# A change to a kernel

A Trainium2 kernel in raw Bass. Each change is traced through the code before it is run; then its result is given, and at the end why.

## The inputs

From the reference program:

~~~python
kernel_name = 'mk_macaron_d1_jaxref_r8_c8e35f'
_drawn_inputs = setup_inputs
def setup_inputs(seed: int=0):
    np.random.seed(seed)
    _w = jnp.asarray
    def _L0_attn_setup():
        import jax, jax.numpy as jnp
        import numpy as np
        DIM = 128
        def _circ_conv(x, key):
            D = x.shape[-1]
            return jnp.fft.irfft(jnp.fft.rfft(x, axis=-1) * jnp.fft.rfft(key), n=D, axis=-1)
        def _circ_corr(x, key):
            D = x.shape[-1]
            return jnp.fft.irfft(jnp.fft.rfft(x, axis=-1) * jnp.conj(jnp.fft.rfft(key)), n=D, axis=-1)
        key = jax.random.key(seed)
        k0, k1, k2 = jax.random.split(key, 3)
        B, T, D = (4, 256, DIM)
        x = jax.random.normal(k0, (B, T, D), dtype=jnp.float32)
        bind_key = jax.random.normal(k1, (D,), dtype=jnp.float32) * 0.02
        unbind_key = jax.random.normal(k2, (D,), dtype=jnp.float32) * 0.02
        gate = jnp.ones((1,), dtype=jnp.float32)
        decay = jnp.asarray(0.9, dtype=jnp.float32)
        return {'x': x, 'bind_key': bind_key, 'unbind_key': unbind_key, 'gate': gate, 'decay': decay}
    _L0_attn_in = _L0_attn_setup()
    def _L0_ffn_setup():
        import jax, jax.numpy as jnp
        import numpy as np
        B, T, C, H, E = (1, 32, 128, 256, 8)
        STD = 0.02
        key = jax.random.key(seed)
        ks = jax.random.split(key, 8)
        f32 = jnp.float32
        return {'x': jax.random.normal(ks[0], (B, T, C), f32), 'up': jax.random.normal(ks[1], (E, H, C), f32) * STD, 'gate': jax.random.normal(ks[2], (E, H, C), f32) * STD, 'down': jax.random.normal(ks[3], (E, C, H), f32) * STD, 'router': jax.random.normal(ks[4], (E, C), f32) * STD, 'w_up_s': jax.random.normal(ks[5], (H, C), f32) * STD, 'w_gate_s': jax.random.normal(ks[6], (H, C), f32) * STD, 'w_down_s': jax.random.normal(ks[7], (C, H), f32) * STD}
    _L0_ffn_in = _L0_ffn_setup()
    _d = {'L0_attn_x': _L0_attn_in['x'], 'L0_attn_bind_key': _L0_attn_in['bind_key'], 'L0_attn_unbind_key': _L0_attn_in['unbind_key'], 'L0_attn_gate': _L0_attn_in['gate'], 'L0_attn_decay': _L0_attn_in['decay'], 'L0_ffn_up': _L0_ffn_in['up'], 'L0_ffn_gate': _L0_ffn_in['gate'], 'L0_ffn_down': _L0_ffn_in['down'], 'L0_ffn_router': _L0_ffn_in['router'], 'L0_ffn_w_up_s': _L0_ffn_in['w_up_s'], 'L0_ffn_w_gate_s': _L0_ffn_in['w_gate_s'], 'L0_ffn_w_down_s': _L0_ffn_in['w_down_s']}
    _x0 = _d['L0_attn_x']
    _d['L0_attn_x'] = jax.random.normal(jax.random.fold_in(jax.random.key(seed), 1), (16, 256, 128), dtype=_x0.dtype)
    del _x0
    return _d
def setup_inputs(seed=0):
    import zlib
    import numpy as np
    out = dict(_drawn_inputs(seed))
    spreads = {}
    factors = {'L0_ffn_up': 8.0,
     'L0_ffn_gate': 8.0,
     'L0_ffn_down': 8.0,
     'L0_ffn_router': 8.0,
     'L0_ffn_w_up_s': 8.0,
     'L0_ffn_w_gate_s': 8.0,
     'L0_ffn_w_down_s': 8.0}
    for name, (base, spread) in spreads.items():
        noise = np.random.default_rng([zlib.crc32(name.encode()), seed]).standard_normal(out[name].shape)
        drawn = base * np.exp(spread * noise) if base else spread * noise
        out[name] = jnp.asarray(drawn.astype(out[name].dtype))
    for name, factor in factors.items():
        out[name] = (out[name] * factor).astype(out[name].dtype)
    return out
~~~

## The kernel

This version passes the check below. Parts that the changes do not touch are left out, as marked.

~~~python
from contextlib import ExitStack
import concourse.bass as bass
from concourse import mybir
ALU = mybir.AluOpType
ACT = mybir.ActivationFunctionType
AX = mybir.AxisListType
F32 = mybir.dt.float32
BF16 = mybir.dt.bfloat16
I32 = mybir.dt.int32
P = 128
C = 128
E = 8
SHARED = E
H = 256
HH = H // P
B, T = 16, 256
N = B * T
NT = N // P
TPG = 4
G = NT // TPG
GC = TPG * P
ROW = C + 4
CAP = N + P
# ... lines 24 to 30 stand in the diff
PAIRS = BU // 2
DUMP = N + E * P
EPS = 1e-05
# ... lines 34 to 42 stand in the diff
    return not isinstance(j, int) or j * BU + s + 3 < NBL
def with_blocks(eng, step):
    for s in range(BU):
        step(0, s)
    with eng.Fori(1, NB // BU) as j:
        for s in range(BU):
            step(j, s)
    for b in range(NB // BU * BU, NB):
        step(b // BU, b % BU, more=b + 1 < NB)
def build(nc, x_in, gu_in, dn_in, router_in, bind_in, unbind_in, gate_in, decay_in, out):
    x_dram = x_in.rearrange("b t c -> (b t) c").rearrange("(i p) c -> p i c", p=P)
    out_dram = out.rearrange("b t c -> (b t) c").rearrange("(i p) c -> p i c", p=P)
    dispatched = nc.dram_tensor("dispatched", [E * CAP, ROW], F32, kind="Internal")
    returned = nc.dram_tensor("returned", [DUMP * (E + 1), C], F32, kind="Internal")
    returned_tiles = returned[0:N, :].rearrange("(i p) c -> p i c", p=P)
    with ExitStack() as ctx:
        def sb(name, shape, dt=F32):
            return ctx.enter_context(nc.sbuf_tensor(name, shape, dt))
        def sem(name):
            return ctx.enter_context(nc.semaphore(name))
        gu = sb("gu", [P, E + 1, 2 * H])
        dn = sb("dn", [P, E + 1, HH, C])
        routerT = sb("routerT", [P, E])
        ident = sb("ident", [P, P])
        before = sb("before", [P, P], BF16)
        ones = sb("ones", [P, P], BF16)
        region = sb("region", [P, E], BF16)
        prefer = sb("prefer", [P, TPG * E])
# ... lines 71 to 76 stand in the diff
        pads = sb("pads", [P, E, ROW])
        hank_b = sb("hank_b", [P, P])
        hank_u = sb("hank_u", [P, P])
        mix = sb("mix", [P, C])
        gate = sb("gate", [P, 1])
        decay = sb("decay", [P, 2])
        keep = sb("keep", [P, GC])
        xres = sb("xres", [P, NT, C])
        xn = sb("xn", [P, NT, ROW])
        xa = sb("xa", [P, 2 * TPG, C])
        back = sb("back", [P, NT, C])
        xnT = sb("xnT", [P, 2, GC])
        scanned = sb("scanned", [P, 2, GC])
        st = {k: sb("st_" + k, [P, TPG, 6]) for k in "fa"}
# ... lines 91 to 93 left out
        scale = {k: sb("scale_" + k, [P, NT]) for k in "fa"}
# ... lines 95 to 105 left out
        blk = sb("blk", [P, E])
        blk_upto = sb("blk_upto", [P, E, E])
        blk_end = sb("blk_end", [P, E])
        last_blk = sb("last_blk", [P, 1])
        real_blk = sb("real_blk", [P, NBL])
        past = sb("past", [P, NBL, E])
# ... lines 112 to 118 stand in the diff
        tab_exp = sb("tab_exp", [P, LOADS + 1], I32)
        tab_row = sb("tab_row", [P, NBL], I32)
        sg = sb("sg", [P, HH, GC])
        hs = sb("hs", [P, 2, HH, GC])
        xs = sb("xs", [P, BU, ROW])
# ... lines 124 to 127 left out
        wgu = sb("wgu", [P, WR, 2 * H])
        wdn = sb("wdn", [P, WR, HH * C])
        ey = sb("ey", [P, BU, C])
        bank = [ctx.enter_context(nc.psum_tensor(f"bank{i}", [P, GC], F32)) for i in range(8)]
        tp = {"f": bank[0], "a": bank[1]}
        rt = bank[2]
        o_ps = bank[3]
# ... lines 135 to 137 left out
        table_const = sem("table_const")
        const_chain = sem("const_chain")
        x_in = [sem(f"x_in{i}") for i in range(len(X_LOADS))]
        small_in = sem("small_in")
        shared_in, experts_in = sem("shared_in"), sem("experts_in")
        tanh_done, setup, mix_raw = sem("tanh_done"), sem("setup"), sem("mix_raw")
        bn_done = {k: sem("bn_done_" + k) for k in "fa"}
        stats = {k: sem("stats_" + k) for k in "fa"}
        rstd_done = {k: sem("rstd_done_" + k) for k in "fa"}
        normed = {k: sem("normed_" + k) for k in "fa"}
        turned = {k: sem("turned_" + k) for k in "fa"}
# ... lines 149 to 156 left out
        down_done, half_done = sem("down_done"), sem("half_done")
        totals, tabs, pads_at = sem("totals"), sem("tabs"), sem("pads_at")
        table_ready, pad_sent = sem("table_ready"), sem("pad_sent")
        back_in = [sem(f"back_in{k}") for k in range(G)]
        x1_done, scan_done, mixed = sem("x1_done"), sem("scan_done"), sem("mixed")
# ... lines 162 to 166 left out
        blk_wgu, blk_wdn = sem("blk_wgu"), sem("blk_wdn")
        blk_gu, blk_silu, blk_mul = sem("blk_gu"), sem("blk_silu"), sem("blk_mul")
# ... lines 169 to 175 left out
        def tile(buf, i):
            return buf[:, bass.ds(i, 1), :].rearrange("p a c -> p (a c)")
        def by_tile(ap):
            return ap.rearrange("p (t e) -> p t e", t=TPG)
        def valid(k):
            return 0 <= k < G
        def is_int(j):
            return isinstance(j, int)
        def steps(body, lag, ahead):
            for k in range(-ahead, G + lag):
                body(k)
        def expert_of(digits, b):
            return digits >> 3 * ((b - FETCH) % BU) & E - 1
        def load_digits(eng, i):
            return eng.value_load(tab_exp[0:1, bass.ds(i, 1)], min_val=0, max_val=E ** BU - 1)
        def send_pads(eng, experts):
            for e in experts:
                row = eng.value_load(pad_row[0:1, e:e + 1], min_val=0, max_val=E * CAP - P)
                eng.dma_start(dispatched[bass.ds(row, P), :], pads[:, e, :]).then_inc(pad_sent, 16)
        def stand(eng):
            eng.nop(nofuse=True)
        def wait_pos(eng, s, value):
            if not (isinstance(value, int) and value <= 0):
                eng.wait_ge(s, value)
        @block.sync
        def _(sp):
            def load_x(i):
                lo, hi = X_LOADS[i]
                sp.dma_start(xres[:, lo * TPG:hi * TPG, :], x_dram[:, lo * TPG:hi * TPG, :]).then_inc(x_in[i], 16)
            load_x(0)
            load_x(1)
            sp.dma_start(routerT[:], router_in).then_inc(small_in, 16)
            sp.dma_start(gu[:, SHARED, :], gu_in[:, SHARED, :]).then_inc(shared_in, 16)
            sp.dma_start(dn[:, SHARED, :, :], dn_in[:, SHARED, :, :]).then_inc(shared_in, 16)
            load_x(2)
            for key, hank in ((bind_in, hank_b), (unbind_in, hank_u)):
                windows = bass.AP(key.tensor, 0, [[1, P], [1, P]])
                sp.dma_start(hank[:], windows).then_inc(small_in, 16)
            sp.dma_start(gate[:], gate_in.partition_broadcast(P)).then_inc(small_in, 16)
            sp.dma_start(decay[:, 0:1], decay_in.partition_broadcast(P)).then_inc(small_in, 16)
            load_x(3)
            sp.dma_start(gu[:, 0:E, :], gu_in[:, 0:E, :]).then_inc(experts_in, 16)
            sp.dma_start(dn[:, 0:E, :, :], dn_in[:, 0:E, :, :]).then_inc(experts_in, 16)
            def load_block(f, j, s):
                b = j * BU + s
                wait_pos(sp, blk_turn, f * (NBL // 2) + (j - 1) * PAIRS + s // 2 + 1)
                stand(sp)
                first_use = isinstance(j, int) and j == 0
                wait_pos(sp, blk_tok, f * NB if first_use else f * NB + b - BU + 1)
                stand(sp)
                row = sp.value_load(tab_row[0:1, bass.ds(b, 1)], min_val=0, max_val=E * CAP - P)
                sp.dma_start(xs[:, s, :], dispatched[bass.ds(row, P), :]).then_inc(blk_in[s], 16)
            sp.wait_ge(table_const, N_TABLE_CONST)
            for f in range(2):
                sp.wait_ge(pads_at, f + 1)
                send_pads(sp, range(0, PADS_SP))
                sp.wait_ge(table_ready, f + 1)
# ... lines 233 to 241 left out
                for k in range(G):
                    sp.dma_start(tiles(back, k), returned_tiles[:, k * TPG:(k + 1) * TPG, :]).then_inc(back_in[k], 16)
            sp.wait_ge(stored, 16 * G)
        @block.gpsimd
        def _(pool):
            chained = [0]
            small = dict(allow_small_or_imprecise_dtypes=True)
            def chain(ins):
                chained[0] += 1
                ins.then_inc(const_chain, 1)
                pool.wait_ge(const_chain, chained[0])
            chain(nc.gpsimd.memset(ident[:], 0.0))
            nc.gpsimd.affine_select(out=ident[:], in_=ident[:], compare_op=ALU.not_equal, fill=1.0, base=0,
                                    pattern=[[-1, P]], channel_multiplier=1).then_inc(const_made, 1)
# ... lines 256 to 258 left out
            nc.gpsimd.iota(xn[:, :, C:C + 1].bitcast(I32), [[P, NT], [0, 1]], base=0, channel_multiplier=1,
                           **small).then_inc(const_made, 1)
            last_row = pool.to_reg(E * CAP - 1)
            last_back = pool.to_reg(DUMP * (E + 1) - 1)
            def rstd(kind, n, k):
                s = rstd_done[kind]
                pool.wait_ge(stats[kind], n + 1)
                m, sc = tiles(mv[kind], k), cols(scale[kind], k)
                nc.gpsimd.tensor_tensor(var[kind][:], m[:, :, 1], eps[:], ALU.add).then_inc(s, 1)
                pool.wait_ge(s, n * RSTD_STEPS + 1)
                nc.gpsimd.tensor_tensor(sc, var[kind][:], minus_half[:], ALU.pow).then_inc(s, 1)
                pool.wait_ge(s, n * RSTD_STEPS + 2)
                nc.gpsimd.tensor_tensor(mr[kind][:], sc, m[:, :, 0], ALU.mult).then_inc(s, 1)
                if kind == "a":
                    nc.gpsimd.tensor_tensor(cols(scale_more, k), sc, minus_one[:], ALU.subtract)
                pool.wait_ge(s, n * RSTD_STEPS + 3)
                nc.gpsimd.tensor_tensor(cols(shift[kind], k), mr[kind][:], minus_one[:], ALU.mult).then_inc(s, 1)
            def scatter(f, k):
                pool.wait_ge(slotted, f * G + k + 1)
                for i in range(k * TPG, (k + 1) * TPG):
                    nc.gpsimd.indirect_dma_start(
                        dispatched[:, :], bass.IndirectOffsetOnAxis(slot[:, i:i + 1], 0),
                        xn[:, i, :], None, bounds_check=last_row).then_inc(sent, 16)
            def first_ffn(k):
                if valid(k + 2):
                    rstd("f", k + 2, k + 2)
# ... lines 285 to 292 stand in the diff
                    scatter(1, k)
            def experts(f):
                def tokens(j, s):
                    pool.wait_ge(blk_in[s], (f * LOADS + j + 1) * 16)
                    wait_pos(pool, blk_out[s], (f * slot_blocks(s) + j) * 16)
                    nc.gpsimd.tensor_tensor(token[:, s:s + 1], xs[:, s, C:C + 1].bitcast(I32),
                                            to_replica[:, bass.ds(j * BU + s, 1)], ALU.add).then_inc(blk_tok, 1)
                def send(j, s):
                    pool.wait_ge(blk_tok, f * NB + j * BU + s + 1)
                    pool.wait_ge(blk_y, f * NB + j * BU + s + 1)
                    stand(pool)
# ... lines 304 to 306 left out
                def step(j, s, more=True):
# ... lines 308 to 310 left out
                pool.wait_ge(table_ready, f + 1)
                tokens(0, 0)
                with_blocks(pool, step)
            pool.wait_ge(const_made, 4)
            first_ffn(-2)
            nc.gpsimd.memset(xn[:, :, C + 1:ROW], 0.0).then_inc(const_made, 1)
            chain(nc.gpsimd.memset(ones[:], 1.0))
            nc.gpsimd.affine_select(out=before[:], in_=ones[:], compare_op=ALU.is_gt, fill=0.0, base=0,
                                    pattern=[[1, P]], channel_multiplier=-1).then_inc(const_made, 1)
            nc.gpsimd.iota(by_tile(prefer[:]), [[0, TPG], [-1, E]], base=E, channel_multiplier=0,
                           **small).then_inc(const_made, 1)
            nc.gpsimd.iota(region[:], [[CAP // P, E]], base=0, channel_multiplier=0, **small).then_inc(const_made, 1)
            nc.gpsimd.memset(chosen[:, 0, TPG, :], 0.0).then_inc(const_made, 1)
            first_ffn(-1)
# ... lines 325 to 330 stand in the diff
            chain(nc.gpsimd.memset(upto[:], 1.0))
            nc.gpsimd.affine_select(out=upto[:], in_=upto[:], compare_op=ALU.is_ge, fill=0.0, base=0,
                                    pattern=[[1, E], [-1, E]], channel_multiplier=0).then_inc(table_const, 1)
            chain(nc.gpsimd.memset(pads[:], 0.0))
            nc.gpsimd.iota(pads[:, :, C:C + 1].bitcast(I32), [[P, E], [0, 1]], base=N, channel_multiplier=1,
                           **small).then_inc(table_const, 1)
# ... lines 337 to 343 stand in the diff
            def norm(kind, n, k, dst, at):
                act.wait_ge(rstd_done[kind], (n + 1) * RSTD_STEPS)
                for t in range(TPG):
                    i = k * TPG + t
                    last = nc.scalar.activation(dst[:, at * TPG + t, 0:C], xres[:, i, :], ACT.Identity,
                                                bias=shift[kind][:, i:i + 1], scale=scale[kind][:, i:i + 1])
                last.then_inc(normed[kind], 1)
            def add_self(k):
                act.wait_ge(normed["a"], k + 1)
                for i in range(k * TPG, (k + 1) * TPG):
                    last = nc.scalar.activation(xres[:, i, :], xres[:, i, :], ACT.Identity,
                                                bias=shift["a"][:, i:i + 1], scale=scale_more[:, i:i + 1])
                last.then_inc(selfed, 1)
            def evac_rows(n):
                act.wait_ge(turned["f"], n + 1)
                wait_pos(act, gu_done, (n - 1) * HH)
                nc.scalar.activation(xnT[:, n % 2, :], tp["f"][:], ACT.Copy).then_inc(xnT_ready, 1)
            def silu_half(n, h):
                act.wait_ge(gu_done, n * HH + h + 1)
                wait_pos(act, mult_done, (n - 1) * HH + h + 1)
                nc.scalar.activation(sg[:, h, :], g_ps[h][:], ACT.Silu).then_inc(silu_done, 1)
            def front(f, k):
                n = f * G + k
                if valid(k):
                    evac_rows(n)
                if f == 1 and valid(k + 2):
# ... lines 370 to 386 stand in the diff
                    n = j * BU + pair * 2 - 2
                    wait_pos(act, blk_gu, f * NB if isinstance(n, int) and n < 2 else f * NB + n)
                    nc.scalar.activation(xsT[:, pair % 2, :, :],
                                         bank[pair % 2][:, 0:2 * P].rearrange("p (s c) -> p s c", s=2),
                                         ACT.Copy).then_inc(blk_xT, 1)
                def silu(b, r):
                    act.wait_ge(blk_gu, f * NB + b + 1)
                    wait_pos(act, blk_mul, f * NB + b - 1)
                    nc.scalar.activation(eg[:, r, :], bank[4 + r][:, 0:H], ACT.Silu).then_inc(blk_silu, 1)
                def evac_y(j, s):
                    act.wait_ge(blk_dn, f * NB + j * BU + s + 1)
                    wait_pos(act, blk_out[s], 16 * (f * slot_blocks(s) + j))
                    nc.scalar.activation(ey[:, s, :], bank[2 + s % 2][:, 0:C], ACT.Copy).then_inc(blk_y, 1)
                def copy_down(b, r, e):
                    wait_pos(act, blk_dn, f * NB + b - WR + 1)
                    stand(act)
                    nc.scalar.activation(wdn[:, r, :], tile(dn[:].rearrange("p e h c -> p e (h c)"), e),
                                         ACT.Copy).then_inc(blk_wdn, 1)
                def step(j, s, more=True):
                    b = j * BU + s
                    if s == 0:
                        digits[0] = load_digits(act, j + 1)
# ... lines 409 to 414 left out
                    if not is_int(j) or b + FETCH < NB:
                        copy_down(b + FETCH, (s + FETCH) % WR, expert_of(digits[0], s + FETCH))
                    if s % 2 and ahead(j, s):
                        evac_pair(j + (s + 3) // BU, (s + 3) % BU // 2)
                wait_pos(act, blk_dn, f * NB)
                act.wait_ge(experts_in, 16 * 2)
                act.wait_ge(table_ready, f + 1)
                digits = [load_digits(act, 0)]
                for b in range(FETCH):
                    copy_down(b, b, expert_of(digits[0], b))
                evac_pair(0, 0)
# ... lines 426 to 436 stand in the diff
                act.dma_start(out_dram[:, k * TPG:(k + 1) * TPG, :], tiles(xres, k)).then_inc(stored, 16)
        @block.vector
        def _(dve):
# ... lines 440 to 448 stand in the diff
            def add_half(k, what, done):
                nc.vector.scalar_tensor_tensor(out=tiles(xres, k), in0=what, scalar=0.5, in1=tiles(xres, k),
                                               op0=ALU.mult, op1=ALU.add).then_inc(done, 1)
            def add_back(f, k, done):
                dve.wait_ge(back_in[k], 16 * (f + 1))
                add_half(k, tiles(back, k), done)
            def scan(k):
                dve.wait_ge(turned["a"], k + 1)
                wait_pos(dve, mixed, k - 1)
                nc.vector.tensor_tensor_scan(scanned[:, k % 2, :], keep[:], tp["a"][:], 0.0, ALU.mult,
                                             ALU.add).then_inc(scan_done, 1)
            def add_retrieved(k):
                dve.wait_ge(mixed, k + 1)
                dve.wait_ge(selfed, k + 1)
                nc.vector.tensor_tensor(tiles(xres, k), by_tile(o_ps[:]), tiles(xres, k), ALU.add).then_inc(x2_done, 1)
                dve.wait_ge(x2_done, k + 1)
            def mult(n, h):
                dve.wait_ge(silu_done, n * HH + h + 1)
                wait_pos(dve, down_done, n - 1)
                nc.vector.tensor_tensor(hs[:, n % 2, h, :], sg[:, h, :], u_ps[h][:], ALU.mult).then_inc(mult_done, 1)
# ... lines 469 to 483 stand in the diff
                link(nc.vector.tensor_reduce(first[:], cand[:], AX.X, ALU.max))
                link(nc.vector.tensor_tensor(one, pr, first[:].unsqueeze(2).to_broadcast([P, TPG, E]), ALU.is_equal))
# ... lines 486 to 507 stand in the diff
                    add_retrieved(k + 2)
# ... lines 509 to 529 stand in the diff
                if f == 0:
# ... lines 531 to 542 stand in the diff
                link(nc.vector.tensor_copy(blk[:], n_blk[:]))
                link(nc.vector.tensor_tensor(blk_upto[:], upto[:], blk[:].unsqueeze(1).to_broadcast([P, E, E]),
                                             ALU.mult))
                link(nc.vector.tensor_reduce(blk_end[:], blk_upto[:], AX.X, ALU.add))
                link(nc.vector.tensor_scalar(last_blk[:], blk_end[:, E - 1:E], -1.0, None, ALU.add))
# ... lines 548 to 578 stand in the diff
                        digits[0] = load_digits(dve, j + 1)
# ... lines 580 to 608 stand in the diff
        @block.tensor
        def _(pe):
            def turn(kind, n, src, at, free):
                pe.wait_ge(normed[kind], n + 1)
                wait_pos(pe, free, n)
                for t in range(TPG):
                    last = nc.tensor.transpose(tp[kind][:, t * P:(t + 1) * P], src[:, at * TPG + t, 0:C], ident[:])
                last.then_inc(turned[kind], 1)
            def gate_up(n, h):
                pe.wait_ge(xnT_ready, n + 1)
                wait_pos(pe, mult_done, (n - 1) * HH + h + 1)
                for ps, at in ((g_ps[h], h * P), (u_ps[h], H + h * P)):
                    last = nc.tensor.matmul(ps[:], gu[:, SHARED, at:at + P], xnT[:, n % 2, :], start=True, stop=True)
                last.then_inc(gu_done, 1)
            def down(n):
                pe.wait_ge(mult_done, (n + 1) * HH)
                for t in range(TPG):
                    for h in range(HH):
                        last = nc.tensor.matmul(o_ps[:, t * C:(t + 1) * C], hs[:, n % 2, h, t * P:(t + 1) * P],
                                                dn[:, SHARED, h, :], start=(h == 0), stop=(h == HH - 1))
                last.then_inc(down_done, 1)
            def front(f, k):
                n, q = f * G + k, k % 2
                if valid(k):
# ... lines 633 to 640 stand in the diff
                    for t in range(TPG):
# ... lines 642 to 647 stand in the diff
                    pe.wait_ge(route, n * ROUTE_STEPS + ROUTE_STEPS - 1)
                    if k == G - 1:
                        count_all()
                    ranks = by_tile(rt[:, RANK])
                    nc.tensor.matmul(ranks, before[:], chosen[:, q, 0:TPG, :], start=True, stop=False)
                    for t in range(TPG - 1):
                        nc.tensor.matmul(ranks[:, t + 1:TPG, :], ones[:],
                                         chosen[:, q, t:t + 1, :].to_broadcast([P, TPG - 1 - t, E]),
                                         start=False, stop=False)
                    nc.tensor.matmul(ranks, ones[:], chosen[:, q, TPG:TPG + 1, :].to_broadcast([P, TPG, E]),
# ... lines 658 to 677 stand in the diff
            def experts(f):
                def turn_pair(j, pair):
                    n = f * LOADS * PAIRS + j * PAIRS + pair
                    wait_pos(pe, blk_xT, n - 1)
                    for s in (2 * pair, 2 * pair + 1):
                        pe.wait_ge(blk_in[s], (f * LOADS + j + 1) * 16)
                        last = nc.tensor.transpose(bank[pair % 2][:, s % 2 * P:(s % 2 + 1) * P], xs[:, s, 0:C],
                                                   ident[:])
                    last.then_inc(blk_turn, 1)
                def gate_up_block(j, s):
                    b = j * BU + s
                    pe.wait_ge(blk_xT, f * LOADS * PAIRS + j * PAIRS + s // 2 + 1)
                    pe.wait_ge(blk_wgu, f * NB + b + 1)
                    wait_pos(pe, blk_mul, f * NB + b - 1)
                    for i in range(2 * HH):
                        last = nc.tensor.matmul(bank[4 + s % 2][:, i * P:(i + 1) * P],
                                                wgu[:, s % WR, i * P:(i + 1) * P], xsT[:, s // 2 % 2, s % 2, :],
                                                start=True, stop=True)
                    last.then_inc(blk_gu, 1)
                def down_block(b, s):
                    pe.wait_ge(blk_mul, f * NB + b + 1)
                    pe.wait_ge(blk_wdn, f * NB + b + 1)
                    wait_pos(pe, blk_y, f * NB + b - 1)
                    for h in range(HH):
                        last = nc.tensor.matmul(bank[2 + s % 2][:, 0:C], eh[:, s % 2, h * P:(h + 1) * P],
                                                wdn[:, s % WR, h * C:(h + 1) * C],
                                                start=(h == 0), stop=(h == HH - 1))
                    last.then_inc(blk_dn, 1)
                def step(j, s, more=True):
# ... lines 707 to 713 left out
                pe.wait_ge(table_ready, f + 1)
                turn_pair(0, 0)
                pe.wait_ge(half_done, (f + 1) * G)
                gate_up_block(0, 0)
                with_blocks(pe, step)
            pe.wait_ge(const_made, N_CONST)
            pe.wait_ge(small_in, 16 * 5)
            nc.tensor.matmul(tp["a"][:, 0:C], hank_u[:], hank_b[:], start=True, stop=True).then_inc(mix_raw, 1)
            pe.wait_ge(shared_in, 16 * 2)
            steps(lambda k: front(0, k), 2, 0)
# ... lines 724 to 730 stand in the diff
    import numpy as np
    import concourse.bacc as bacc
    from concourse.bass_utils import run_bass_kernel_spmd
    def a(x):
        return np.asarray(x)
    gates = np.concatenate([a(L0_ffn_gate), a(L0_ffn_w_gate_s)[None]], 0)
    ups = np.concatenate([a(L0_ffn_up), a(L0_ffn_w_up_s)[None]], 0)
    gu = np.concatenate([gates, ups], 1).transpose(2, 0, 1)
    downs = np.concatenate([a(L0_ffn_down), a(L0_ffn_w_down_s)[None]], 0)
    dn = downs.reshape(E + 1, C, HH, P).transpose(3, 0, 2, 1)
    arrays = {
        "x": a(L0_attn_x),
        "gu": gu,
        "dn": dn,
        "router": a(L0_ffn_router).T,
        "bind": np.concatenate([a(L0_attn_bind_key)] * 2),
        "unbind": np.concatenate([a(L0_attn_unbind_key)] * 2),
        "gate": a(L0_attn_gate).reshape(1),
        "decay": a(L0_attn_decay).reshape(1),
# ... lines 750 to 752 left out
    ins = [nc.dram_tensor("in_" + name, v.shape, mybir.dt.from_np(v.dtype), kind="ExternalInput").ap()
           for name, v in arrays.items()]
    out = nc.dram_tensor("out", (B, T, C), F32, kind="ExternalOutput").ap()
    build(nc, *ins, out)
    r = run_bass_kernel_spmd(nc, [{"in_" + name: v for name, v in arrays.items()}], core_ids=[0])
    return r.results[0]["out"]
~~~

## The check

Each version is built for the chip and then run in the instruction-level simulator with its race detector on. The run must end, and the outputs must be finite and agree with the reference within bounds. A version can fail by a data race, a semaphore race, a deadlock, NaN or inf, wrong values, a read of memory that it has not written, or a refusal by the build. The simulator fills memory that was never written with NaN and refuses most reads of bytes that still belong to an earlier tile. The race detector takes semaphore waits and drains, with what follows from them, as order. Queue order serves between TensorE's matmuls and transposes, except in the row-tile case below; on another engine it does not order a compute instruction's write after an earlier compute instruction's read, whatever the distance. It also counts as data races, when nothing orders them, two engines on one PSUM bank and 32-partition quadrant, reads included; two matmuls from different row tiles of one tiling mode into one bank and quadrant; and two Pool instructions in which different Q7 cores both read or both write the same 16 partitions, the cores being counted from each operand's start partition. A wait on an engine's compute instruction covers its earlier compute instructions. Most reads of SBUF or PSUM bytes last written under another tensor's name are refused, padding included.

## Change 1, to the kernel above

~~~diff
--- before.py
+++ after.py
@@ -24,7 +24,7 @@
 X_LOADS = ((0, 1), (1, 2), (2, 4), (4, G))
 NB = NT + E - 1
 NBL = NB + 1
-PADS_SP = 6
+PADS_SP = 5
 WR = 4
 FETCH = 3
 BU = 8
@@ -34,9 +34,9 @@
 LOADS = NBL // BU
 ROUTE_STEPS = 7
 RSTD_STEPS = 4
-TAB_STEPS = 17
+TAB_STEPS = 15
 N_CONST = 10
-N_TABLE_CONST = 5 + BU
+N_TABLE_CONST = 6 + BU
 def slot_blocks(s):
     return len(range(s, NB, BU))
 def ahead(j, s):
@@ -71,6 +71,7 @@
         pad_base = sb("pad_base", [P, E])
         upto = sb("upto", [P, E, E])
         block_no = sb("block_no", [P, NBL])
+        block_dump = sb("block_dump", [P, NBL])
         minus_half = sb("minus_half", [P, TPG])
         minus_one = sb("minus_one", [P, TPG])
         eps = sb("eps", [P, TPG])
@@ -112,7 +113,7 @@
         past_n = sb("past_n", [P, NBL, E])
         blk_exp = sb("blk_exp", [P, (LOADS + 1) * BU])
         blk_from = sb("blk_from", [P, NBL])
-        extra = sb("extra", [P, NBL])
+        unused = sb("unused", [P, E])
         to_replica = sb("to_replica", [P, NBL], I32)
         digit = sb("digit", [P, BU])
         packed = sb("packed", [P, LOADS + 1, BU])
@@ -285,8 +286,8 @@
                 if valid(k):
                     scatter(0, k)
             def middle(k):
-                if valid(k + 3):
-                    rstd("a", k + 3, k + 3)
+                if valid(k + 4):
+                    rstd("a", k + 4, k + 4)
                 if valid(k + 2):
                     rstd("f", G + k + 2, k + 2)
                 if valid(k):
@@ -325,6 +326,7 @@
             first_ffn(0)
             nc.gpsimd.iota(pad_base[:], [[CAP, E]], base=0, channel_multiplier=0, **small).then_inc(table_const, 1)
             nc.gpsimd.iota(block_no[:], [[1, NBL]], base=0, channel_multiplier=0, **small).then_inc(table_const, 1)
+            nc.gpsimd.iota(block_dump[:], [[DUMP, NBL]], base=0, channel_multiplier=0, **small).then_inc(table_const, 1)
             nc.gpsimd.memset(blk_exp[:], 0.0).then_inc(table_const, 1)
             for u in range(BU):
                 nc.gpsimd.memset(digit[:, u:u + 1], float(E ** u)).then_inc(table_const, 1)
@@ -337,7 +339,7 @@
             for k in range(1, G):
                 first_ffn(k)
             experts(0)
-            steps(middle, 0, 3)
+            steps(middle, 0, 4)
             experts(1)
         @block.scalar
         def _(act):
@@ -370,17 +372,16 @@
                     add_self(k + 2)
                 if valid(k + 1):
                     norm("f", n + 1, k + 1, xn, k + 1)
-                for h in range(HH):
-                    if valid(k - 1):
-                        silu_half(n - 1, h)
+                if valid(k - 1):
+                    silu_half(n - 1, 0)
+                if f == 1 and valid(k + 3):
+                    wait_pos(act, turned["a"], k + 2)
+                    norm("a", k + 3, k + 3, xa, (k + 3) % 2)
+                if valid(k - 1):
+                    silu_half(n - 1, 1)
                 if k == G - 1:
                     act.wait_ge(pads_at, f + 1)
                     send_pads(act, range(PADS_SP, E))
-            def middle(k):
-                front(1, k)
-                if valid(k + 3):
-                    wait_pos(act, turned["a"], k + 2)
-                    norm("a", k + 3, k + 3, xa, (k + 3) % 2)
             def experts(f):
                 def evac_pair(j, pair):
                     act.wait_ge(blk_turn, f * LOADS * PAIRS + j * PAIRS + pair + 1)
@@ -426,11 +427,14 @@
                 silu(0, 0)
                 with_blocks(act, step)
                 evac_y((NB - 1) // BU, (NB - 1) % BU)
-            steps(lambda k: front(0, k), 1, 1)
-            act.wait_ge(small_in, 16 * 5)
-            nc.scalar.activation(decay[:, 1:2], decay[:, 0:1], ACT.Tanh, scale=0.5).then_inc(tanh_done, 1)
+            def first_ffn(k):
+                front(0, k)
+                if k == 0:
+                    act.wait_ge(small_in, 16 * 5)
+                nc.scalar.activation(decay[:, 1:2], decay[:, 0:1], ACT.Tanh, scale=0.5).then_inc(tanh_done, 1)
+            steps(first_ffn, 1, 1)
             experts(0)
-            steps(middle, 1, 3)
+            steps(lambda k: front(1, k), 1, 3)
             experts(1)
             for k in range(G):
                 act.wait_ge(x3_done, k + 1)
@@ -440,9 +444,12 @@
             def stats_of(kind, n, k):
                 wait_pos(dve, stats[kind], n)
                 for t in range(TPG):
-                    last = nc.vector.bn_stats(st[kind][:, t, :], xres[:, k * TPG + t, :])
-                last.then_inc(bn_done[kind], 1)
-                dve.wait_ge(bn_done[kind], n + 1)
+                    moments(kind, k, t)
+                aggregate(kind, n, k)
+            def moments(kind, k, t):
+                nc.vector.bn_stats(st[kind][:, t, :], xres[:, k * TPG + t, :]).then_inc(bn_done[kind], 1)
+            def aggregate(kind, n, k):
+                dve.wait_ge(bn_done[kind], (n + 1) * TPG)
                 for t in range(TPG):
                     last = nc.vector.bn_aggr(mv[kind][:, k * TPG + t, :], st[kind][:, t, :])
                 last.then_inc(stats[kind], 1)
@@ -469,15 +476,19 @@
             def add_shared(n, k):
                 dve.wait_ge(down_done, n + 1)
                 add_half(k, by_tile(o_ps[:]), half_done)
-            def choose(n, q):
+            def choose(n, q, kind, m, k):
                 step = [0]
                 def link(ins):
                     step[0] += 1
                     ins.then_inc(route, 1)
+                    if valid(k) and step[0] <= TPG:
+                        moments(kind, k, step[0] - 1)
                     dve.wait_ge(route, n * ROUTE_STEPS + step[0])
                 lg, pr, one = by_tile(rt[:, LOG]), by_tile(prefer[:]), chosen[:, q, 0:TPG, :]
                 dve.wait_ge(logits, n + 1)
                 wait_pos(dve, route, n * ROUTE_STEPS)
+                if valid(k):
+                    wait_pos(dve, stats[kind], m)
                 link(nc.vector.tensor_reduce(top[:], lg, AX.X, ALU.max))
                 link(nc.vector.tensor_tensor(cand[:], lg, top[:].unsqueeze(2).to_broadcast([P, TPG, E]), ALU.is_ge))
                 link(nc.vector.tensor_tensor(cand[:], cand[:], pr, ALU.mult))
@@ -486,22 +497,28 @@
                 with nc.allow_low_precision("whole numbers up to NT"):
                     nc.vector.tensor_reduce(chosen[:, 1 - q, TPG, :], chosen[:, q, :, :].rearrange("p t e -> p e t"),
                                             AX.X, ALU.add).then_inc(route, 1)
+                if valid(k):
+                    aggregate(kind, m, k)
             def place_rows(n, k, q):
                 dve.wait_ge(ranked, n + 1)
                 wait_pos(dve, slotted, n)
                 nc.vector.tensor_tensor(place[:], by_tile(rt[:, RANK]), chosen[:, q, 0:TPG, :],
                                         ALU.mult).then_inc(route, 1)
+                if valid(k - 1):
+                    mult(n - 1, 1)
                 dve.wait_ge(route, (n + 1) * ROUTE_STEPS)
                 with nc.allow_low_precision("whole numbers"):
                     nc.vector.tensor_reduce(cols(slot, k), place[:], AX.X, ALU.add).then_inc(slotted, 1)
             def front(f, k):
                 n, q = f * G + k, k % 2
-                if f == 0 and valid(k + 2):
-                    load = [i for i, (lo, hi) in enumerate(X_LOADS) if lo <= k + 2 < hi][0]
+                kind, later = ("f", k + 2) if f == 0 else ("a", k + 4)
+                if f == 0 and valid(later):
+                    load = [i for i, (lo, hi) in enumerate(X_LOADS) if lo <= later < hi][0]
                     dve.wait_ge(x_in[load], 16)
-                    stats_of("f", n + 2, k + 2)
-                if valid(k):
-                    choose(n, q)
+                if valid(k):
+                    choose(n, q, kind, later, later)
+                elif valid(later):
+                    stats_of(kind, later, later)
                 if valid(k - 1):
                     mult(n - 1, 0)
                 if f == 1 and valid(k + 2):
@@ -509,21 +526,24 @@
                     stats_of("f", n + 2, k + 2)
                 if valid(k):
                     place_rows(n, k, q)
-                if valid(k - 1):
+                elif valid(k - 1):
                     mult(n - 1, 1)
                 if k == G - 1:
                     pads_behind(f)
+                if k == G + 1:
+                    first_weights(f)
                 if valid(k - 2):
                     add_shared(n - 2, k - 2)
                 if k == G - 1:
-                    tables(f)
+                    block_experts()
+                if k == G:
+                    tables()
             def middle(k):
-                if valid(k + 3):
-                    add_back(0, k + 3, x1_done)
-                    dve.wait_ge(x1_done, k + 4)
-                    stats_of("a", k + 3, k + 3)
                 if valid(k + 2):
                     scan(k + 2)
+                if valid(k + 4):
+                    add_back(0, k + 4, x1_done)
+                    dve.wait_ge(x1_done, k + 5)
                 front(1, k)
             def pads_behind(f):
                 dve.wait_ge(totals, f + 1)
@@ -531,12 +551,12 @@
                     dve.wait_ge(table_const, N_TABLE_CONST)
                 wait_pos(dve, table_ready, f)
                 nc.vector.tensor_tensor(pad_row[:], rt[:, TOT], pad_base[:], ALU.add).then_inc(pads_at, 1)
-            def tables(f):
-                step = [0]
-                def link(ins):
-                    step[0] += 1
-                    ins.then_inc(tabs, 1)
-                    dve.wait_ge(tabs, f * TAB_STEPS + step[0])
+            tab_steps = [0]
+            def link(ins):
+                tab_steps[0] += 1
+                ins.then_inc(tabs, 1)
+                dve.wait_ge(tabs, tab_steps[0])
+            def block_experts():
                 tot = rt[:, TOT]
                 link(nc.vector.tensor_scalar(n_up[:], tot, float(P - 1), None, ALU.add))
                 link(nc.vector.tensor_scalar(n_blk[:], n_up[:], P.bit_length() - 1, None, ALU.logical_shift_right))
@@ -548,31 +568,37 @@
                 link(nc.vector.tensor_scalar(real_blk[:], block_no[:], last_blk[:], None, ALU.min))
                 link(nc.vector.tensor_tensor(past[:], real_blk[:].unsqueeze(2).to_broadcast([P, NBL, E]),
                                              blk_end[:].unsqueeze(1).to_broadcast([P, NBL, E]), ALU.is_ge))
-                exps = blk_exp[:, BU - FETCH:BU - FETCH + NBL]
-                link(nc.vector.tensor_reduce(exps, past[:], AX.X, ALU.add))
-                link(nc.vector.tensor_tensor(past_n[:], past[:], blk[:].unsqueeze(1).to_broadcast([P, NBL, E]),
+                link(nc.vector.tensor_reduce(blk_exp[:, BU - FETCH:BU - FETCH + NBL], past[:], AX.X, ALU.add))
+                link(nc.vector.tensor_scalar(unused[:], blk[:], float(-P), float(CAP), ALU.mult, ALU.add))
+            def tables():
+                link(nc.vector.tensor_tensor(past_n[:], past[:], unused[:].unsqueeze(1).to_broadcast([P, NBL, E]),
                                              ALU.mult))
                 link(nc.vector.tensor_reduce(blk_from[:], past_n[:], AX.X, ALU.add))
-                link(nc.vector.tensor_tensor(blk_from[:], real_blk[:], blk_from[:], ALU.subtract))
-                link(nc.vector.tensor_scalar(blk_from[:], blk_from[:], float(P), None, ALU.mult))
-                link(nc.vector.tensor_tensor(extra[:], block_no[:], real_blk[:], ALU.subtract))
-                link(nc.vector.tensor_scalar(to_replica[:], extra[:], float(DUMP), None, ALU.mult))
+                link(nc.vector.scalar_tensor_tensor(out=to_replica[:], in0=real_blk[:], scalar=float(-DUMP),
+                                                    in1=block_dump[:], op0=ALU.mult, op1=ALU.add))
                 link(nc.vector.tensor_tensor(packed[:], blk_exp[:].rearrange("p (j s) -> p j s", s=BU),
                                              digit[:].unsqueeze(1).to_broadcast([P, LOADS + 1, BU]), ALU.mult))
                 with nc.allow_low_precision("whole numbers below 2 ** 24"):
                     link(nc.vector.tensor_reduce(tab_exp[:], packed[:], AX.X, ALU.add))
-                nc.vector.scalar_tensor_tensor(out=tab_row[:], in0=exps, scalar=float(CAP), in1=blk_from[:],
+                nc.vector.scalar_tensor_tensor(out=tab_row[:], in0=real_blk[:], scalar=float(P), in1=blk_from[:],
                                                op0=ALU.mult, op1=ALU.add).then_inc(table_ready, 1)
+            def copy_up(f, b, r, e):
+                wait_pos(dve, blk_gu, f * NB + b - WR + 1)
+                stand(dve)
+                nc.vector.tensor_copy(wgu[:, r, :], tile(gu, e)).then_inc(blk_wgu, 1)
+            def first_weights(f):
+                wait_pos(dve, blk_gu, f * NB)
+                dve.wait_ge(experts_in, 16 * 2)
+                dve.wait_ge(table_ready, f + 1)
+                digits = load_digits(dve, 0)
+                for b in range(FETCH):
+                    copy_up(f, b, b, expert_of(digits, b))
             def experts(f):
                 def mul(b, r):
                     dve.wait_ge(blk_silu, f * NB + b + 1)
                     wait_pos(dve, blk_dn, f * NB + b - 1)
                     nc.vector.tensor_tensor(eh[:, r, :], eg[:, r, :], bank[4 + r][:, H:2 * H],
                                             ALU.mult).then_inc(blk_mul, 1)
-                def copy_up(b, r, e):
-                    wait_pos(dve, blk_gu, f * NB + b - WR + 1)
-                    stand(dve)
-                    nc.vector.tensor_copy(wgu[:, r, :], tile(gu, e)).then_inc(blk_wgu, 1)
                 def step(j, s, more=True):
                     b = j * BU + s
                     if s == 0:
@@ -580,29 +606,29 @@
                     if more:
                         mul(b + 1, (s + 1) % 2)
                     if not is_int(j) or b + FETCH < NB:
-                        copy_up(b + FETCH, (s + FETCH) % WR, expert_of(digits[0], s + FETCH))
-                wait_pos(dve, blk_gu, f * NB)
-                dve.wait_ge(experts_in, 16 * 2)
-                dve.wait_ge(table_ready, f + 1)
-                digits = [load_digits(dve, 0)]
-                for b in range(FETCH):
-                    copy_up(b, b, expert_of(digits[0], b))
+                        copy_up(f, b + FETCH, (s + FETCH) % WR, expert_of(digits[0], s + FETCH))
+                digits = [None]
                 mul(0, 0)
                 with_blocks(dve, step)
-            steps(lambda k: front(0, k), 2, 2)
-            dve.wait_ge(mix_raw, 1)
-            nc.vector.tensor_scalar(mix[:], tp["a"][:, 0:C], gate[:], None, ALU.mult).then_inc(setup, 1)
-            dve.wait_ge(tanh_done, 1)
-            nc.vector.tensor_scalar(decay[:, 0:1], decay[:, 1:2], 0.5, 0.5, ALU.mult, ALU.add).then_inc(setup, 1)
-            nc.vector.memset(keep[:], 1.0).then_inc(setup, 1)
+            def prepare_attention():
+                dve.wait_ge(mix_raw, 1)
+                nc.vector.tensor_scalar(mix[:], tp["a"][:, 0:C], gate[:], None, ALU.mult).then_inc(setup, 1)
+                dve.wait_ge(tanh_done, 1)
+                nc.vector.tensor_scalar(decay[:, 0:1], decay[:, 1:2], 0.5, 0.5, ALU.mult, ALU.add).then_inc(setup, 1)
+                nc.vector.memset(keep[:], 1.0).then_inc(setup, 1)
+                dve.wait_ge(setup, 3)
+                nc.vector.tensor_scalar(keep[:], keep[:], decay[:, 0:1], None, ALU.mult).then_inc(setup, 1)
+                dve.wait_ge(setup, 4)
+                nc.vector.memset(keep[:].rearrange("p (b t) -> p b t", t=T)[:, :, 0], 0.0).then_inc(setup, 1)
+                dve.wait_ge(setup, 5)
+            def first_ffn(k):
+                front(0, k)
+                if k == 0:
+                    prepare_attention()
+            steps(first_ffn, 2, 2)
             nc.vector.memset(chosen[:, 0, TPG, :], 0.0).then_inc(setup, 1)
-            dve.wait_ge(setup, 4)
-            nc.vector.tensor_scalar(keep[:], keep[:], decay[:, 0:1], None, ALU.mult).then_inc(setup, 1)
-            dve.wait_ge(setup, 5)
-            nc.vector.memset(keep[:].rearrange("p (b t) -> p b t", t=T)[:, :, 0], 0.0).then_inc(setup, 1)
-            dve.wait_ge(setup, 6)
             experts(0)
-            steps(middle, 2, 3)
+            steps(middle, 2, 4)
             experts(1)
             for k in range(G):
                 add_back(1, k, x3_done)
@@ -633,8 +659,6 @@
                     turn("f", n, xn, k, xnT_ready)
                 if valid(k - 1):
                     gate_up(n - 1, 0)
-                if f == 1 and valid(k + 2):
-                    turn("a", k + 2, xa, q, scan_done)
                 if valid(k):
                     pe.wait_ge(xnT_ready, n + 1)
                     wait_pos(pe, route, n * ROUTE_STEPS)
@@ -642,6 +666,14 @@
                         last = nc.tensor.matmul(rt[:, t * E:(t + 1) * E], xnT[:, q, t * P:(t + 1) * P], routerT[:],
                                                 start=True, stop=True)
                     last.then_inc(logits, 1)
+                if f == 1 and valid(k + 2):
+                    pe.wait_ge(scan_done, k + 3)
+                    if valid(k - 3):
+                        pe.wait_ge(half_done, n - 2)
+                    for t in range(TPG):
+                        last = nc.tensor.matmul(o_ps[:, t * C:(t + 1) * C], scanned[:, q, t * P:(t + 1) * P],
+                                                mix[:], start=True, stop=True)
+                    last.then_inc(mixed, 1)
                 if valid(k - 1):
                     gate_up(n - 1, 1)
                 if valid(k):
@@ -658,20 +690,14 @@
                                      start=False, stop=False)
                     nc.tensor.matmul(ranks, ones[:], region[:].unsqueeze(1).to_broadcast([P, TPG, E]),
                                      start=False, stop=True).then_inc(ranked, 1)
-                if f == 1 and valid(k + 2):
-                    pe.wait_ge(scan_done, k + 3)
-                    if valid(k - 3):
-                        pe.wait_ge(half_done, n - 2)
-                    for t in range(TPG):
-                        last = nc.tensor.matmul(o_ps[:, t * C:(t + 1) * C], scanned[:, q, t * P:(t + 1) * P],
-                                                mix[:], start=True, stop=True)
-                    last.then_inc(mixed, 1)
                 if valid(k - 2):
                     if f == 1 and valid(k + 2):
                         pe.wait_ge(x2_done, k + 3)
                     else:
                         wait_pos(pe, half_done, n - 2)
                     down(n - 2)
+                if f == 1 and valid(k + 3):
+                    turn("a", k + 3, xa, 1 - q, scan_done)
             def count_all():
                 nc.tensor.matmul(rt[:, TOT], ones[:], chosen[:, G % 2, TPG, :], start=True,
                                  stop=True).then_inc(totals, 1)
@@ -724,7 +750,7 @@
             pe.wait_ge(setup, 1)
             experts(0)
             pe.wait_ge(setup, 6)
-            steps(lambda k: front(1, k), 2, 2)
+            steps(lambda k: front(1, k), 2, 3)
             experts(1)
 def kernel(L0_attn_x, L0_attn_bind_key, L0_attn_unbind_key, L0_attn_gate, L0_attn_decay, L0_ffn_up, L0_ffn_gate,
            L0_ffn_down, L0_ffn_router, L0_ffn_w_up_s, L0_ffn_w_gate_s, L0_ffn_w_down_s):
~~~

### Trace

1. The hunks, in order.
   - Constants: `PADS_SP` 6→5, `TAB_STEPS` 17→15, `N_TABLE_CONST` 5+BU→6+BU.
   - SBUF: `block_dump` is added. `extra` is replaced by `unused`.
   - Pool: `middle` normalises group k+4 with 4 steps ahead, and a `block_dump` iota is added.
   - ACT: norm "a" moves into `front` between the two SiLU halves. The tanh moves from after the first FFN into a new `first_ffn`.
   - DVE: `stats_of` is split into `moments` and `aggregate`, interleaved in `choose`; `mult(n-1, 1)` moves into `place_rows`; `tables` is split in two with new arithmetic; the first weight copies move ahead; attention preparation moves to k=0.
   - PE: the retrieval matmuls into `o_ps` move before `gate_up(n-1, 1)`, the turn of "a" moves to the end of `front` for k+3, and `ahead` goes from 2 to 3.

2. Constant counts. The `table_const` increments are pad_base, block_no, block_dump, blk_exp, BU digits, upto and the pads iota. That is 6+BU, which matches. Links in `block_experts`: n_up, n_blk, blk, blk_upto, blk_end, last_blk, real_blk, past, exps, unused = 10. Links in `tables`: past_n, blk_from, to_replica, packed, tab_exp = 5. The cumulative `tab_steps` reaches 15, then 30, and waits on its own count. The pads are split range(0,5) on SP and range(5,8) on ACT, so the total is still 8.

3. Does the table arithmetic keep its values? Old row: exp·CAP + (real − Σpast·blk)·P. New row: real·P + Σpast·(CAP − P·blk). Since exp = Σpast, these are equal. The old replica offset (block_no − real)·DUMP equals block_dump − DUMP·real, and 5120·39 is exact in fp32. `unused` is linked before `tables` reads it, and `block_dump` is covered by the `table_const` wait in `pads_behind(0)`. This closes.

4. `setup` counts. mix 1, decay 2, keep memset 3, keep multiply 4, column memset 5, `chosen` memset 6. PE's `pe.wait_ge(setup, 6)` is met by exactly the last. The `chosen[:, 0, TPG, :]` memset follows PE's `count_all` read through `totals` in `pads_behind(0)`. DVE's next read of it comes after `route` waits on later DVE instructions, which cover the memset. This closes.

5. Could the DVE wait inside `prepare_attention` hang? It waits on `mix_raw`, which PE raises before its first `front`, and on `tanh_done`, which ACT raises without needing DVE's k=0 preparation. PE needs `const_made` 10, and Pool raises that after `first_ffn(-1)`, which needs only stats for groups 0 and 1. No cycle is found.

6. The moved tanh, statement by statement:
   `if k == 0:` / `act.wait_ge(small_in, 16 * 5)`, then at the outer indentation `nc.scalar.activation(decay[:, 1:2], decay[:, 0:1], ACT.Tanh, scale=0.5).then_inc(tanh_done, 1)`.
   Only the wait is under the condition. `steps(first_ffn, 1, 1)` runs k = −1, 0, …, 8, so ten tanh instructions are issued.
   Question: at k=−1, is the read of `decay[:, 0:1]` ordered after its DMA, `sp.dma_start(decay[:, 0:1], decay_in.partition_broadcast(P)).then_inc(small_in, 16)`? ACT's earlier work there is `front(0, -1)`. `valid(-1)` is false and f is 0, so only `norm("f", 0, 0, xn, 0)` applies. It waits for `rstd_done["f"]` 4, which follows `stats["f"]` 1 and then `x_in[0]` 16.
   None of these names `small_in`. The DMA of `x_in[0]` is a different DMA on the same SP queue, issued earlier. The Trainium skill's DMA page states that two DMAs through one engine are not ordered and that the completion semaphore is the ordering available. An earlier load's semaphore therefore says nothing about `decay`. The DMA write and the ACT read are unordered.

7. Question: is the DVE side also exposed? `prepare_attention` does `dve.wait_ge(tanh_done, 1)` and then writes `decay[:, 0:1]` from `decay[:, 1:2]`. Count 1 comes from the k=−1 tanh, so the wait may pass on the value taken before the DMA landed. The k=0 tanh and the eight after it (k=1..8) read `decay[:, 0:1]`, the column DVE overwrites, and write `decay[:, 1:2]`, the column DVE reads. Does anything hold them?
   DVE's only wait on this semaphore is for 1, and ACT waits for nothing in `setup`. Take k=8 on ACT: its tanh comes after `silu_half(7, 1)`, and follows DVE's `mult` work from after k=0, so the late ones follow the DVE write through those waits. That order makes them read the already transformed decay, and their output is unused. The k=0 tanh has no such chain: DVE at k=0 waits for 1, while ACT's second tanh may run beside the DVE write and read. That is a second unordered pair, independent of DMA timing.

8. If in some run the k=−1 read precedes the DMA's landing, it sees unwritten bytes, which would give NaN in `keep`. If it follows, the number could be right. `decay` is queued behind x loads of 256, 256 and 512 KiB and the shared weights, while ACT waits through bn_stats, bn_aggr and four Pool operations. Timing does not settle which happens. The lack of order is the same either way.

9. Remaining pipeline, f=1. PE at k=−3 turns "a" group 0 from xa slot `1 - q` = 0, with q = (−3)%2 = 1. ACT wrote slot (k+3)%2 = 0. At k=0 ACT writes group 3 in slot 1 after `turned["a"]` ≥ 2, so group 1 has left it. DVE at k=−4 adds back group 0, waits `x1_done` 1 and takes stats. At k=0 it adds group 4, then `choose` interleaves moments for 4 with `stats["a"]` ≥ 4 first, and aggregate waits `bn_done` 20. PE's turn of k+3 waits `scan_done` k+3, given by DVE's `scan(k+2)` in the same step. At k=3 the `o_ps` overwrite waits `half_done` for group 0, and `down` then waits `x2_done` 6. This closes.

10. First weights: at k=9 DVE waits `blk_gu` f·39 and `table_ready` f+1, which `tables` issued at k=8. `experts_in` depends only on SP loads. The `digits` list is filled at s=0 of the first step. This closes.

11. Ranking: the unguarded k=−1 tanh against the `decay` DMA is unordered on every schedule and is the earliest. The k=0 tanh against DVE's rewrite of the same columns follows. NaN or an unwritten read is only possible, depending on load timing. No hang was found that would forestall them. The expected failure is a data race on `decay`.

Verdict before the run: it fails with a data race (chance of passing: 3 in 100).

### Result

The version failed with a data race.

~~~text
RaceCondition: Single-core race (core 0)
READ(decay) without proper synchronization with prior op WRITE(decay) that updates small_in to 80, but this READ only waited on small_in >= 0. The prior op is SDMA packets on HWDGE queue of SP (qSPDynamicHW) engines 0,1,2,3,4,5,6,7,8,9,10,11,12,13,14,15 (#9 on engine 0).
Prior Instruction I-61 :  SP DMACopy out=[dt.float32@decay_set:[[2, 128], [1, 1]]] in=[dt.float32@in_decay_set:[[0, 128], [1, 1]]] queue=qSPDynamicHW mode=Copy oob_is_err=True cce_op=AluOpType.bypass single_packet=False ant_dge_precooked=True  update:S[small_in]+=16
Current Instruction I-1775 : ACT Activation out=[dt.float32@decay_set+1:[[2, 128], [1, 1]]] in=[dt.float32@decay_set:[[2, 128], [1, 1]], 0, 0.5, 0] func=ActivationFunctionType.Tanh  update:S[tanh_done]++1
~~~

## Trying a fix

Steps 6 and 7 found this. The read in I-1775 is the tanh at k = −1, issued under `small_in >= 0`. The write in I-61 is the `decay` load that takes `small_in` to 80. A repair can put the tanh itself under `if k == 0:`, so it waits and runs once.

~~~diff
--- before.py
+++ after.py
@@ -432,5 +432,5 @@
                 if k == 0:
                     act.wait_ge(small_in, 16 * 5)
-                nc.scalar.activation(decay[:, 1:2], decay[:, 0:1], ACT.Tanh, scale=0.5).then_inc(tanh_done, 1)
+                    nc.scalar.activation(decay[:, 1:2], decay[:, 0:1], ACT.Tanh, scale=0.5).then_inc(tanh_done, 1)
             steps(first_ffn, 1, 1)
             experts(0)
~~~

One tanh remains, behind `small_in` 80, and `tanh_done` 1 now orders DVE's rewrite of `decay` after it. ACT at k=0 needs statistics only for groups 0 and 1, which DVE issues before `prepare_attention`, so no wait cycle appears. The moved `o_ps` matmuls are held by `scan_done`, which follows the previous `add_retrieved`. The remaining risk is a second fault in the large reordering or in lines left out. Chance of passing: 85 in 100.

The patched version passed the check.

The pass confirms that the one moved line closes the race. The patched version was not run on a chip. The patch cures the fault: one Tanh remains, issued after `small_in` 80, and DVE's `tanh_done` wait now stands for that very instruction. It gives up no part of the change, since the Tanh keeps its early place at k = 0, and no other printed place shows the slip.

## Why change 1 failed

The rule is the Trainium skill's, on its DMA page: one queue does not order when its DMAs' data lands, and the full completion semaphore is the ordering available. Before the change one Tanh followed `act.wait_ge(small_in, 16 * 5)` directly, with no condition between them. On a chip the k = -1 Tanh could read bytes that have not landed, and `tanh_done` 1 could pass the result on to `keep`. Not run on a chip.

The trace in hindsight. The forecast before the run was right. Step 6 decided it: it saw that only the wait is conditional and traced the k = -1 waits to `x_in[0]` alone.

Step 7 is loose in one place: it singles out the k = 0 Tanh, but the k = 1 Tanh has no chain either, since the waits before it reach only DVE work of `front(0, 0)` and earlier, which precedes `prepare_attention`. The second fault of step 7, the k = 0 Tanh beside DVE's write of `decay[:, 0:1]`, is not named by the message and was not run separately. The patched version does not have it, since one Tanh remains and DVE waits for it.

Step 8 says too much where an early read "would give NaN in `keep`": the k = 0 Tanh waits for `small_in` 80 and may rewrite `decay[:, 1:2]` from the landed value before DVE reads it, so NaN in `keep` does not follow.

The pass also supports the closings of steps 2 to 4, 9 and 10 for the simulator, and step 5's finding of no cycle. Step 5 is wrong that Pool raises `const_made` to 10 after `first_ffn(-1)`: the last increments stand between `first_ffn(-2)` and `first_ffn(-1)`, so PE's wait for 10 needs only the statistics of group 0.

To carry over. When a one-time setup instruction is moved into a loop body under a condition such as `if k == 0:`, check that the instruction itself is inside the condition, behind its semaphore wait, and trace the earliest trip, here k = -1, for a read before the DMA's completion wait.
